# A change to a kernel

A Trainium2 kernel in raw Bass. Each change is traced through the code before it is run; then its result is given, and at the end why.

## The inputs

The reference program's inputs, by name, type and shape:

~~~text
x: float32 [32, 64, 256]
ctx_1024: float32 [32, 1601, 256]
mask_BxSxS2_ik1: int32 [32, 64, 1601]
L0_xattn_Wq: float32 [256, 256]
L0_xattn_bq: float32 [256]
L0_xattn_Wk: float32 [256, 256]
L0_xattn_bk: float32 [256]
L0_xattn_Wv: float32 [256, 256]
L0_xattn_bv: float32 [256]
L0_attn_Wq: float32 [256, 256]
L0_attn_bq: float32 [256]
L0_attn_Wk: float32 [256, 256]
L0_attn_bk: float32 [256]
L0_attn_Wv: float32 [256, 256]
L0_attn_bv: float32 [256]
L0_attn_Wo: float32 [256, 256]
L0_attn_bo: float32 [256]
L0_attn_dp_w1: float32 [256, 128]
L0_attn_dp_b1: float32 [128]
L0_attn_ln_g: float32 [128]
L0_attn_ln_b: float32 [128]
L0_attn_dp_w2: float32 [128, 1]
L0_attn_dp_b2: float32 [1]
L0_attn_g_w1: float32 [1, 16]
L0_attn_g_b1: float32 [16]
L0_attn_g_w2: float32 [16, 1]
L0_attn_g_b2: float32 [1]
L0_ffn_wqkv: float32 [24, 256]
L0_ffn_w1: float32 [8, 1408, 256]
L0_ffn_w2: float32 [8, 256, 704]
~~~

## The kernel

This version passes the check below. Parts that the changes do not touch are left out, as marked.

~~~python
from contextlib import ExitStack
import numpy as np
import concourse.bass as bass
from concourse import mybir
F32 = mybir.dt.float32
BF16 = mybir.dt.bfloat16
F16 = mybir.dt.float16
I32 = mybir.dt.int32
U32 = mybir.dt.uint32
ALU = mybir.AluOpType
ACT = mybir.ActivationFunctionType
AX = mybir.AxisListType
P = 128
B, S, D = 32, 64, 256
NK = 1601
H, DH = 16, 16
E, F, TOP = 8, 704, 2
DC = D // P
TOK = B * S
TILES = TOK // P
KT = -(-NK // P)
KROWS = [min(P, NK - P * t) for t in range(KT)]
KC = 4
PAIRS = H // 2
# ... lines 25 to 29 left out
DP = D // 2
GW = 16
FT = -(-F // P)
FROWS = [min(P, F - P * t) for t in range(FT)]
PARTS = ((0, 0), (0, 1), (1, 0))
# ... lines 35 to 41 stand in the diff
CH = 512
NCH = TOK // CH
NEWTON = 15
# ... lines 45 to 51 stand in the diff
NR = TOP * TILES * E
UN = FT // 2
VSCALE = 1024.0
WP = 2 * F
HOT = 4
N_IOTA = 16 * 10
KW = -(-NK // (4 * DC)) * DC
NKP = KC * KW
KUNITS = [(c + 2 * half, t) for half in range(2) for t in range(DC) for c in range(2)]
VU = -(-KT // 2)
MUNITS = 2 * PAIRS
KSPLIT = 2 * KW // P
def steps(text):
    return [(w.rstrip("0123456789"), int("0" + w.lstrip("ABCDEFGHIJKLMNOPQRSTUVWXYZ"))) for w in text.split()]
PE_ORDER = steps("K0 S0 S1 K1 K2 S2 K3 W0 M0 S3 W1 M1 K4 M2 S4 W2 M3 K5 S5 M4 K6 W3 M5 W4 K7 M6 S6 M7 S7 M8 V0 M9 S8 W5 M10 S9 W6 "
# ... lines 67 to 73 stand in the diff
def holders():
    uses = [(kind, n, (0, 1) if kind == "M" else (BANK[kind, n],)) for kind, n in PE_ORDER if kind in "KMVT"]
    held = {}
    for at, (kind, n, banks) in enumerate(uses):
# ... lines 78 to 88 left out
def after(eng, sem, n):
    if isinstance(n, int) and n <= 0:
        return
    eng.wait_ge(sem, n)
def program(nc, a, out):
    with ExitStack() as ctx:
        def sb(name, shape, dt=F32):
            return ctx.enter_context(nc.sbuf_tensor(name, shape, dt))
        def sem(name):
            return ctx.enter_context(nc.semaphore(name))
        score = ctx.enter_context(nc.psum_tensor("score", [P, 4, 512], F32))
# ... lines 100 to 106 stand in the diff
        ln_st = sb("ln_st", [P, TILES, 6])
        ln_mv = sb("ln_mv", [P, TILES, 2])
        ln_ve, ln_y, ln_t = (sb(f"ln_{w}", [P, TILES]) for w in ("ve", "y", "t"))
# ... lines 110 to 115 stand in the diff
        s_stats, s_mv, s_newton, s_xn = sem("ln_stats_done"), sem("ln_mv_done"), sem("newton_step_done"), sem("xn_ready")
        s_xt = sem("xn_turned")
# ... lines 118 to 133 left out
        with ExitStack() as c1:
            def sb1(name, shape, dt=F32):
                return c1.enter_context(nc.sbuf_tensor(name, shape, dt))
            wq = sb1("wq", [P, DC, D])
            wk = sb1("wk", [P, DC, D])
            wv = sb1("wv", [P, DC, D])
# ... lines 140 to 163 stand in the diff
            lift = sb1("lift", [P, 1])
            hold_v = sb1("hold_v", [P, 2])
# ... lines 166 to 188 stand in the diff
            pv_done = sem("pv_done")
# ... lines 190 to 197 stand in the diff
            N_CONSTS = 16 * len(CONSTS)
            def periods(eng, period):
                last = B // 2 - 1
# ... lines 201 to 208 left out
            def has_later(b):
                return not (isinstance(b, int) and b + 2 >= B)
            def chunk(n):
                return slice(KW * n, KW * n + KW)
            with nc.Block() as block:
                @block.sync
                def _(sp):
# ... lines 216 to 255 stand in the diff
                    def add(i):
                        pool.wait_ge(att_done, i * 4 + 4)
                        tile = x_all[:, bass.ds(i, 1), :].rearrange("p o d -> p (o d)")
# ... lines 259 to 262 left out
                    def low_part(b, j, kt):
                        u = (KT * j + kt) % 3
                        pool.wait_ge(exp_done, b * KT + (kt + 1))
# ... lines 266 to 279 left out
                    pool.tensor_tensor(x_all[:], x_all[:], bv[:].unsqueeze(1).to_broadcast([P, TILES, D]), ALU.add).then_inc(bv_added, 1)
                    pool.wait_ge(bv_added, 1)
                    periods(pool, period)
                    add(B // 2 - 1)
# ... lines 284 to 292 stand in the diff
                    dve.wait_ge(x_in, 16)
                    for t in range(TILES):
# ... lines 295 to 301 left out
                    dve.tensor_scalar(bks[:], bk[:], CSCALE, None, ALU.mult).then_inc(wp_ready, 1)
                    dve.wait_ge(wp_high, 2)
                    for w, parts in ((wk, wkp), (wv, wvp)):
                        dve.scalar_tensor_tensor(parts[:, 1], w[:], CSCALE, parts[:, 0], ALU.mult, ALU.subtract).then_inc(wp_ready, 1)
                    dve.wait_ge(wp_ready, 3)
                    for n in range(NCH):
                        for t in range(n * (CH // P), (n + 1) * (CH // P)):
                            after(dve, s_xt, DC * (t - 1))
                            dve.tensor_scalar(xn[:, t % 2, :], x_all[:, t, :], ln_mv[:, t, 0:1], ln_y[:, t:t + 1],
                                              ALU.subtract, ALU.mult).then_inc(s_xn, 1)
                        for t in range(DC):
                            cols = slice(CH * n, CH * n + CH)
# ... lines 314 to 319 stand in the diff
                        dve.wait_ge(v_done, b * VU + (u + 1))
                        parts = v[0:n, j, 2 * u:2 * u + tiles].rearrange("k t p z w -> k (t p) z w")
                        new = ring[0:n, BANK["V", u], 0:tiles * D].rearrange("p (h w) -> p h w", w=2 * DH)
                        dve.tensor_copy(parts[:, :, 0, 0:2 * DH], new).then_inc(vh_kept, 1)
                    def keep_vl(b, j, u):
# ... lines 325 to 329 left out
                        dve.tensor_tensor(parts[:, :, 1, 0:2 * DH], new, parts[:, :, 0, 0:2 * DH], ALU.subtract).then_inc(v_kept, 1)
                    def keep_kl(b, k):
                        c, t = KUNITS[k]
                        dve.wait_ge(kh_kept, b * KPROJ + (k + 1))
                        dve.scalar_tensor_tensor(kl[:, t, chunk(c)], ring[:, BANK["K", k], 0:KW], bks[:, t:t + 1], kh[:, t, chunk(c)],
                                                 ALU.add, ALU.subtract).then_inc(k_kept, 1)
                    def normalize(b, i, j):
                        dve.wait_ge(pv_done, b * KT + KT)
                        for jj in range(2):
# ... lines 339 to 344 left out
                            dve.reciprocal(rs[q, 0:WHOLE], two[:, :, 0, 2 * DH]).then_inc(rs_done, 1)
                            dve.reciprocal(rs[q, WHOLE:PAIRS], one[:, 2 * DH:PW]).then_inc(rs_done, 1)
                        dve.wait_ge(rs_done, b * 8 + 8)
                        for jj in range(2):
                            q = slice(S * jj, S * jj + S)
                            two = o_acc[q, 0:OUT[WHOLE]].rearrange("q (p z w) -> q p z w", z=2, w=PW)
                            dve.tensor_tensor(osum[q, 0:WHOLE], osum[q, 0:WHOLE], two[:, :, 1, DH * jj:DH * jj + DH], ALU.add).then_inc(osum_done, 1)
                        dve.wait_ge(osum_done, b * 2 + 2)
                        after(dve, x2_ready, i)
                        for jj in range(2):
                            q = slice(S * jj, S * jj + S)
                            dve.tensor_tensor(att[64 * j:64 * j + S, :].rearrange("q (p o d) -> q p o d", p=PAIRS, o=2)[:, :, jj],
                                              osum[q], rs[q].unsqueeze(2).to_broadcast([S, PAIRS, DH]), ALU.mult).then_inc(att_done, 1)
                    def maxima(b, j, n):
                        half, p = divmod(n, PAIRS)
# ... lines 360 to 388 stand in the diff
                            if kind == "N" and not (isinstance(b, int) and b < 1):
                                normalize(b - 1, i if j else i - 1, 1 - j)
                            elif kind == "KL" and do_b:
# ... lines 392 to 396 left out
                            elif kind == "VL" and do_b:
                                keep_vl(nb, nj, n)
                            elif kind == "SH" and do_b:
# ... lines 400 to 412 stand in the diff
                def _(act):
                    act.wait_ge(consts_in, N_CONSTS)
                    for w, parts in ((wk, wkp), (wv, wvp)):
                        act.activation(parts[:, 0], w[:], ACT.Copy, scale=CSCALE).then_inc(wp_high, 1)
# ... lines 417 to 423 left out
                    def keep_qh(n):
                        for t in range(DC):
                            act.wait_ge(q_done, DC * n + t + 1)
                            act.activation(qh_all[:, t, CH * n:CH * n + CH], ring[:, t, :], ACT.Identity, bias=bq[:, t:t + 1]).then_inc(qh_kept, 1)
                    act.wait_ge(wp_ready, 1)
                    for n in range(NCH):
                        for t in range(n * (CH // P), (n + 1) * (CH // P)):
                            at = P * t - CH * n
                            act.wait_ge(s_xt, DC * (t + 1))
                            after(act, q_done, DC * (n - 1))
                            act.activation(xw[:, n % 2, 0:DC, at:at + P],
                                           score[:, t % 2, 0:DC * P].rearrange("p (c k) -> p c k", c=DC),
                                           ACT.Copy).then_inc(s_xtc, 1)
                        keep_qh(n)
                    def keep_kh(b, k):
                        c, t = KUNITS[k]
                        after(act, stacked[k // (KPROJ // 2)], b * (16 * 12))
                        act.wait_ge(k_done, b * KPROJ + (k + 1))
                        act.activation(kh[:, t, chunk(c)], ring[:, BANK["K", k], 0:KW], ACT.Identity, bias=bks[:, t:t + 1]).then_inc(kh_kept, 1)
                    def exponentiate(b, j, kt):
                        n, u, slot = KROWS[kt], (KT * j + kt) % 3, (kt + j) % 2
                        act.wait_ge(st_done, b * KT + (kt + 1))
# ... lines 446 to 454 stand in the diff
                            if kind == "KH" and do_b:
                                keep_kh(b + 1, n)
                            elif kind == "E" and do_a:
                                exponentiate(b, j, n)
                            elif kind == "CH" and has_later(b):
                                high_context(b + 2, j, n)
                    periods(act, period)
                @block.tensor
                def _(pe):
                    pe.wait_ge(consts_in, N_CONSTS)
                    def turn_x(t):
                        pe.wait_ge(s_xn, t + 1)
                        after(pe, s_xtc, t - 1)
                        for c in range(DC):
                            pe.transpose(score[:, t % 2, P * c:P * c + P], xn[:, t % 2, P * c:P * c + P],
                                         ident[:]).then_inc(s_xt, 1)
                    for n in range(NCH):
                        for t in range(CH // P):
                            turn_x(n * (CH // P) + t)
                        pe.wait_ge(s_xtc, (n + 1) * (CH // P))
                        for t in range(DC):
                            after(pe, q_kept, DC * (n - 1) + t + 1)
                            for c in range(DC):
                                mm = pe.matmul(ring[:, t, :], wq[:, c, P * t:P * t + P], xw[:, n % 2, c, :],
                                               start=(c == 0), stop=(c == DC - 1))
                            mm.then_inc(q_done, 1)
                    def ring_free(b, kind, n):
                        for held, at, lap in HELD[kind, n]:
                            if held == "K":
                                after(pe, k_kept, (b - lap) * KPROJ + at + 1)
                            elif held == "M":
                                after(pe, m_read, (b - lap) * MUNITS + at + 1)
# ... lines 487 to 493 stand in the diff
                            pe.wait_ge(cl_ready, b * KC + KC)
                        ring_free(b, "K", k)
                        for cc in range(DC):
                            for z, y in PARTS:
                                mm = pe.matmul(ring[:, BANK["K", k], 0:KW], wkp[:, z, cc, P * t:P * t + P], cp[:, j, y, cc, chunk(c)],
                                               start=(cc == 0 and z == y), stop=(cc == DC - 1 and z == 1))
                        mm.then_inc(k_done, 1)
                    def project_v(b, j, u):
                        ring_free(b, "V", u)
                        for half in range(min(2, KT - 2 * u)):
                            kt = 2 * u + half
                            n = KROWS[kt]
                            for cc in range(DC):
                                for z, y in PARTS:
                                    mm = pe.matmul(ring[0:n, BANK["V", u], D * half:D * half + D], cp[:, j, z, cc, P * kt:P * kt + n], wvp[:, y, cc, :],
                                                   start=(cc == 0 and z == y), stop=(cc == DC - 1 and z == 1), skip_group_check=True)
                        mm.then_inc(v_done, 1)
                    def max_scores(b, j, n):
# ... lines 512 to 544 stand in the diff
                        pe.wait_ge(pl_ready, b * KT + (kt + 1))
                        if kt == 0:
                            pe.wait_ge(v_kept, (b + 1) * VU)
                            after(pe, att_done, b * 2)
                        for p in range(PAIRS):
                            high, low = ph[0:n, u, p, :], pl[0:n, u, p, :]
                            at, vv, last = OUT[p], v[0:n, j, kt, p], kt == KT - 1
                            if p < WHOLE:
                                pe.matmul(o_acc[:, at:at + 2 * PW], high, vv.rearrange("k z w -> k (z w)"),
                                          start=(kt == 0 and p == 0), stop=last, skip_group_check=True)
                            else:
                                for z in range(2):
                                    pe.matmul(o_acc[:, at:at + PW], high, vv[:, z, :], start=False, stop=last, skip_group_check=True)
# ... lines 558 to 566 stand in the diff
                            if kind == "S" and do_a:
                                scores_t(b, i, j, n)
                            elif kind == "W" and do_a:
# ... lines 570 to 578 left out
                    pe.wait_ge(init_done, N_INIT)
                    pe.wait_ge(wp_ready, 3)
                    pe.wait_ge(q_kept, DC * NCH)
                    periods(pe, period)
        with ExitStack() as c2:
            def sb2(name, shape, dt=F32):
                return c2.enter_context(nc.sbuf_tensor(name, shape, dt))
            wr = sb2("wr", [P, DC, 3 * E])
            mixed = sb2("mixed", [P, TILES, 3 * E])
            with ExitStack() as c3:
                def sb3(name, shape, dt=F32):
                    return c3.enter_context(nc.sbuf_tensor(name, shape, dt))
# ... lines 591 to 636 left out
                st3, mv3, xn3, turned, xnT_ready = ([sem(f"{n}{z}") for z in range(2)] for n in (
# ... lines 638 to 640 left out
                qb_ready = sem("head_queries_ready")
# ... lines 642 to 663 left out
                def units(eng, first, unit, end):
                    first()
                    def pair(i):
# ... lines 667 to 1018 left out
            before = c2.enter_context(nc.sbuf_tensor("before", [P, TOP, NR + E], BF16))
# ... lines 1020 to 1029 left out
            totb = c2.enter_context(nc.sbuf_tensor("totb", [P, TOP, P], BF16))
# ... lines 1031 to 1034 left out
            slot = c2.enter_context(nc.sbuf_tensor("slot", [P, 3, TOP * TILES], F32))
# ... lines 1036 to 1042 left out
            hot_lo = c2.enter_context(nc.sbuf_tensor("hot_lo", [P, TOP * TILES, P], F16))
            hot_v = c2.enter_context(nc.sbuf_tensor("hot_v", [P, TOP * TILES, 3, NH], F16))
# ... lines 1045 to 1048 left out
            w1p = c2.enter_context(nc.sbuf_tensor("w1p", [P, 2, DC, 2, WP], F16))
            w2p = c2.enter_context(nc.sbuf_tensor("w2p", [P, 2, 2, FT, D], F16))
            xs = c2.enter_context(nc.sbuf_tensor("xs", [P, 3, 2, D], F32))
            xp = c2.enter_context(nc.sbuf_tensor("xp", [P, 2, 2, DC, ST], F16))
            sil = c2.enter_context(nc.sbuf_tensor("sil", [P, 2, 2 * ST], F32))
            he = c2.enter_context(nc.sbuf_tensor("he", [P, 2, 2 * ST], F32))
            hep = c2.enter_context(nc.sbuf_tensor("hep", [P, 2, 2, FT, ST], F16))
# ... lines 1056 to 1069 left out
            with nc.Block() as block:
# ... lines 1071 to 1078 left out
                    def load(i, e):
                        j = i % 2
                        after(sp, ag_done, UN * (i - 1))
                        sp.dma_start(w1p[:, j].rearrange("p c z f -> p c (z f)"),
                                     wsp[e, 0:DC].rearrange("o c p z f -> p (o c) (z f)")).then_inc(w1_in[j], 16)
                        after(sp, y_done, i - 1)
                        whole = wsp[e, DC].rearrange("o p z f -> (o p) z f")
                        sp.dma_start(w2p[:, j, :, 0:FT - 1].rearrange("p z t d -> p z (t d)"), whole[:, :, 0:(FT - 1) * D]).then_inc(w2_in[j], 16)
                        for z in range(2):
                            sp.dma_start(w2p[0:FROWS[-1], j, z, FT - 1].rearrange("r (h f) -> r h f", h=2),
                                         whole[:, z, (FT - 1) * D:WP].rearrange("(r h) f -> r h f", h=2)).then_inc(w2_in[j], 16)
# ... lines 1090 to 1126 left out
                def _(dve):
# ... lines 1128 to 1166 left out
                    def place():
# ... lines 1168 to 1185 left out
                        for n in range(HOT):
                            part = slice(n * (TOP * TILES // HOT), (n + 1) * (TOP * TILES // HOT))
# ... lines 1188 to 1252 left out
                def _(act):
# ... lines 1254 to 1257 left out
                    def silu(i, u):
# ... lines 1259 to 1264 left out
                        else:
                            act.activation(sil[:, g % 2, 0:ST], score[:, b, 0:ST], ACT.Silu, scale=1.0 / WSCALE)
                            act.activation(sil[0:64, g % 2, ST:2 * ST], score[64:128, b, ST:2 * ST], ACT.Silu,
                                           scale=1.0 / WSCALE).then_inc(sil_done, 1)
# ... lines 1269 to 1290 left out
                def _(pe):
                    def turn_rows(i):
                        pe.wait_ge(xg_in[i % 3], 32 * (i // 3) + 32)
                        after(pe, xl_ready, i - 1)
                        for c in range(DC):
                            for half in range(2):
                                mm = pe.transpose(out2[i % 2][:, ST * c + P * half:ST * c + P * half + P], xs[:, i % 3, half, P * c:P * c + P], ident[:])
                        mm.then_inc(xt_done, 1)
                    def up(i, u):
# ... lines 1300 to 1302 left out
                        for bank, part, block in blocks if u < UN - 1 else blocks[0:3]:
                            at = slice(ST * part, ST * part + ST)
                            for c in range(DC):
                                for z, y in PARTS:
                                    mm = pe.matmul(score[:, 2 * (g % 2) + bank, at], w1p[:, i % 2, c, z, P * block:P * block + P], xp[:, i % 2, y, c, :],
                                                   start=(c == 0 and z == y), stop=(c == DC - 1 and z == 1), skip_group_check=True)
                        mm.then_inc(ag_done, 1)
                    def down(i):
# ... lines 1311 to 1313 left out
                        for half in range(2):
                            for p in range(FT):
                                w = FROWS[p]
                                for z, y in PARTS:
                                    mm = pe.matmul(s_ps[:, i % 2, D * half:D * half + D], hep[0:w, i % 2, z, p, P * half:P * half + P], w2p[0:w, i % 2, y, p, :],
                                                   start=(p == 0 and z == y), stop=(p == FT - 1 and z == 1), skip_group_check=True)
                        mm.then_inc(y_done, 1)
                    pe.wait_ge(pick_ready, TOP)
                    for n in range(TOP):
                        mm = pe.matmul(o_acc[:, P * n:P * n + P], pick[:, n].rearrange("p t e -> p (t e)"), ones16[:],
                                       start=True, stop=True, skip_group_check=True)
                    mm.then_inc(tot_done, 1)
                    pe.matmul(proj[:, 0:NR], upper[:], pick[:].rearrange("p k t e -> p (k t e)"), start=True, stop=False, skip_group_check=True)
                    pe.wait_ge(tot_kept, 1)
                    for n in range(TOP):
                        mm = pe.matmul(proj[:, 0:NR + E], totb[:, n], before[:, n], start=False, stop=(n == TOP - 1), skip_group_check=True)
                    mm.then_inc(rank_done, 1)
                    size = TOP * TILES // HOT
                    for n in range(TOP * TILES):
                        if n % size == 0:
                            pe.wait_ge(hot_ready, n // size + 1)
                        mm = pe.matmul(s_ps[:, 0, 0:3 * NH], hot_lo[:, n], hot_v[:, n].rearrange("p v h -> p (v h)"),
                                       start=(n == 0), stop=(n == TOP * TILES - 1))
                    mm.then_inc(inv_done, 1)
# ... lines 1338 to 1350 left out
def kernel(**inputs):
    from concourse import bacc
    from concourse.bass_utils import run_bass_kernel_spmd
    g = {k: np.asarray(w) for k, w in inputs.items()}
    def blocks(w):
# ... lines 1356 to 1363 stand in the diff
    run = np.arange(NR)
    earlier = (run[:, None] % E == run % E) & (run[:, None] // E < run // E)
    before = np.concatenate([earlier, run[:, None] % E == np.arange(E)], 1).reshape(TOP, P, NR + E).transpose(1, 0, 2)
# ... lines 1367 to 1370 left out
    arrays = {
        "x": g["x"].reshape(TOK, D),
        "ctxT": np.ascontiguousarray(g["ctx_1024"].transpose(0, 2, 1)),
        "mask": g["mask_BxSxS2_ik1"],
# ... lines 1375 to 1381 stand in the diff
        "dp_w1": blocks(g["L0_attn_dp_w1"]), "dp_b1": g["L0_attn_dp_b1"], "ln_g": g["L0_attn_ln_g"], "ln_b": g["L0_attn_ln_b"],
        "dp_w2": g["L0_attn_dp_w2"].reshape(DP), "dp_b2": g["L0_attn_dp_b2"], "g_w1": g["L0_attn_g_w1"].reshape(GW),
        "g_b1": g["L0_attn_g_b1"], "g_w2": g["L0_attn_g_w2"].reshape(GW), "g_b2": g["L0_attn_g_b2"],
# ... lines 1385 to 1392 left out
        "ident4": np.tile(np.eye(P), (1, 4)).reshape(P, 4, P).astype(mybir.dt.np(BF16)),
# ... lines 1394 to 1402 left out
~~~

## The check

Each version is built for the chip and then run in the instruction-level simulator with its race detector on. The run must end, and the outputs must be finite and agree with the reference within bounds. A version can fail by a data race, a semaphore race, a deadlock, NaN or inf, wrong values, a read of memory that it has not written, or a refusal by the build. The simulator fills memory that was never written with NaN and refuses most reads of bytes that still belong to an earlier tile.

## Change 1, to the kernel above

~~~diff
--- before.py
+++ after.py
@@ -35,7 +35,7 @@
 CSCALE = 16.0
 SSCALE = 1.0 / (D ** 0.5 * CSCALE)
 BIG = float(2.0 ** 100)
-LEAST = -1e29
+LEAST = -2e9
 EPS = 1e-5
 PIECES = DC + 1
 WSCALE = 64.0
@@ -45,7 +45,9 @@
 UH, UNITS = H // 2, 2 * TILES
 KPROJ = DC * KC
 STRIP = 2 * DH
-STACK = 3 * STRIP
+HALF = P // 2
+SHIFT = 32768.0
+QPB = CH // S
 ST = 256
 NT = (TOP * TOK + E * (ST - 1)) // ST
 NH = NT * ST // P
@@ -67,7 +69,7 @@
                  "M11 V1 M12 S10 M13 W7 W8 V2 W9 S11 M14 S12 W10 M15 V3 V4 V5 W11 W12 T V6")
 ACT_ORDER = steps("KH0 E0 E1 KH1 KH2 KH3 E2 E3 KH4 E4 KH5 CH0 CH1 KH6 E5 KH7 E6 E7 E8 E9 CH2 E10 E11 E12 CH3")
 POOL_ORDER = steps("L0 L1 L2 ADD L3 L4 CL0 L5 L6 CL1 L7 L8 L9 CL2 L10 L11 L12 CL3")
-DVE_ORDER = steps("KL0 N KL1 KL2 KL3 X0 X1 X2 KL4 X3 KL5 X4 KL6 X5 X6 KL7 X7 X8 VH0 X9 VL0 X10 X11 X12 VH1 X13 QB VL1 VH2 VL2 "
+DVE_ORDER = steps("KL0 N KL1 KL2 KL3 X0 X1 X2 KL4 X3 KL5 X4 KL6 X5 X6 KL7 X7 X8 VH0 X9 VL0 X10 X11 X12 VH1 X13 VL1 VH2 VL2 "
                   "X14 X15 SH VH3 VL3 VH4 VL4 VH5 VL5 SPR VH6 MP VL6")
 BANK = {("K", 0): 1, ("K", 1): 0, ("K", 2): 1, ("K", 3): 2, ("K", 4): 2, ("K", 5): 2, ("K", 6): 2, ("K", 7): 2,
         ("V", 0): 2, ("V", 1): 2, ("V", 2): 1, ("V", 3): 2, ("V", 4): 0, ("V", 5): 1, ("V", 6): 0, ("T", 0): 2}
@@ -100,7 +102,7 @@
         ring = ctx.enter_context(nc.psum_tensor("ring", [P, 3, 512], F32))
         o_acc = ctx.enter_context(nc.psum_tensor("o_acc", [P, 512], F32))
         s_ps, proj = ring[:, 0:2], ring[:, 2]
-        mt_ps = ring[64:64 + PAIRS, BANK["T", 0], 0:P]
+        mt_ps = ring[0:STRIP, BANK["T", 0], 0:S]
         x_all = sb("x_all", [P, TILES, D])
         ident = sb("ident", [P, P])
         xn = sb("xn", [P, 2, D])
@@ -110,6 +112,8 @@
         xn_d = nc.dram_tensor("xn_d", (TOK, D), F32).ap()
         acc_d = nc.dram_tensor("acc_d", (TOK + 2 * P, D), F32).ap()
         wsp = nc.dram_tensor("wsp", (E, PIECES, P, 2, WP), F16).ap()
+        q_d = nc.dram_tensor("q_d", (2, D, TOK), F16).ap()
+        qm_d = nc.dram_tensor("qm_d", (P, B, DC * 4 * S), F16).ap()
         xn_stored, acc_stored = sem("xn_stored"), sem("acc_stored")
         consts_in = sem("consts_in")
         x_in = sem("x_in")
@@ -140,24 +144,23 @@
             bq = sb1("bq", [P, DC])
             bk = sb1("bk", [P, DC])
             bv = sb1("bv", [P, D])
-            sel_q = sb1("sel_q", [P, 2, S], F16)
-            sel_m = sb1("sel_m", [64 + PAIRS, PAIRS])
-            qh_all, ql_all = sb1("qh_all", [P, DC, TOK], F16), sb1("ql_all", [P, DC, TOK], F16)
+            sel_q = sb1("sel_q", [P, 4])
+            sel_m = sb1("sel_m", [STRIP, PAIRS])
+            fold = sb1("fold", [P, S])
             cx = sb1("cx", [P, DC, NKP])
             cp = sb1("cp", [P, 2, 2, DC, NKP], F16)
             wkp, wvp = sb1("wkp", [P, 2, DC, D], F16), sb1("wvp", [P, 2, DC, D], F16)
             bks = sb1("bks", [P, DC])
             msk = sb1("msk", [P, NK], I32)
-            mbias = sb1("mbias", [P, NKP], BF16)
-            kaug = sb1("kaug", [64 + PAIRS, 2, NK], BF16)
-            qaug = sb1("qaug", [64 + PAIRS, PAIRS, P], BF16)
+            mbias = sb1("mbias", [P, 2, NKP], BF16)
+            delta = sb1("delta", [P, PAIRS * S], BF16)
             kh = sb1("kh", [P, DC, NKP], F16)
             kl = sb1("kl", [P, DC, NKP], F16)
-            kst = sb1("kst", [STACK, PAIRS, NK], F16)
+            kst = sb1("kst", [P, 2, PAIRS, NK], F16)
             v = sb1("v", [P, 2, KT, PAIRS, 2, PW], F16)
-            qh = sb1("qh", [P, 2, DC, 2, S], F16)
-            ql = sb1("ql", [P, 2, DC, 2, S], F16)
-            qst = sb1("qst", [STACK, 2, PAIRS, 2 * S], F16)
+            qm = sb1("qm", [P, 2, DC, 2, 2 * S], F16)
+            qst = sb1("qst", [P, 2, PAIRS, S], F16)
+            turned = sb1("turned", [STRIP, PAIRS, S], F16)
             pT = sb1("pT", [P, 3, PAIRS * 2 * S])
             ph = sb1("ph", [P, 3, PAIRS, 2 * S], F16)
             pl = sb1("pl", [P, 3, PAIRS, 2 * S], F16)
@@ -166,23 +169,29 @@
             junk = sb1("junk", [P, 2, 2, KW], BF16)
             mx = sb1("mx", [P, PAIRS, 2])
             m8 = sb1("m8", [P, PAIRS])
-            negm = sb1("negm", [P, PAIRS])
+            negm = sb1("negm", [P, STRIP])
             rs = sb1("rs", [P, PAIRS])
             osum = sb1("osum", [P, PAIRS, DH])
             att = sb1("att", [P, D])
             xw = pT[:, 0:2].rearrange("p s (c k) -> p s c k", c=DC)
+            lead = kst[:, 1].rearrange("p h k -> p (h k)")
+            qh_all = lead[:, 0:DC * TOK].rearrange("p (t n) -> p t n", t=DC)
+            ql_all = lead[:, DC * TOK:2 * DC * TOK].rearrange("p (t n) -> p t n", t=DC)
+            qblk = lead[:, 2 * DC * TOK:2 * DC * TOK + DC * 4 * CH].rearrange("p (b t g q) -> p b t g q", t=DC, g=4, q=S)
             ctx_in, ch_ready, cl_ready = sem("ctx_in"), sem("context_high_ready"), sem("context_low_ready")
             wp_high, wp_ready = sem("weights_high_parts"), sem("weight_parts_ready")
-            mask_in, mask_ready, kaug_in = sem("mask_in"), sem("mask_ready"), [sem(f"kaug_in{j}") for j in range(2)]
+            mask_in, mask_ready = sem("mask_in"), sem("mask_ready")
+            blocks_ready, qm_first, qm_rest, q_out = sem("block_queries_ready"), sem("qm_first_out"), sem("qm_rest_out"), sem("queries_out")
+            rows_in, qm_in, shift_in = sem("shift_rows_in"), sem("block_queries_in"), sem("shift_in")
             q_done, qh_kept, q_kept = sem("q_done"), sem("qh_kept"), sem("q_kept")
             init_done, N_INIT = sem("init_done"), 7
             k_done, kh_kept, k_kept = sem("k_done"), sem("kh_kept"), sem("k_kept")
             stacked = [sem(f"keys_stacked{j}") for j in range(2)]
-            qb_ready, qst_in = sem("block_queries_ready"), [sem(f"queries_stacked{j}") for j in range(2)]
+            qst_in = sem("queries_stacked")
             v_done, vh_kept, v_kept = sem("v_done"), sem("vh_kept"), sem("v_kept")
             m_done, m_read = sem("max_scores_done"), sem("max_scores_read")
             m8_done, negm_ready = sem("m8_done"), sem("negm_ready")
-            mt_done, qaug_ready = sem("maxima_turned"), sem("qaug_ready")
+            mt_done, turned_ready = sem("maxima_turned"), sem("turned_maxima_ready")
             st_done, exp_done, pl_ready = sem("scoreT_done"), sem("exp_done"), sem("weights_low_ready")
             bv_added = sem("bv_added")
             osum_done = sem("osum_done")
@@ -190,8 +199,8 @@
             rs_done, att_done = sem("rs_done"), sem("att_done")
             x2_ready = sem("x2_ready")
             CONSTS = [(ident[:], a["ident"]), (sel_q[:], a["sel_q"]),
-                      (sel_m[64:64 + PAIRS, :], a["sel_m"]),
-                      (qaug[0:64, :, :], a["delta"]),
+                      (sel_m[:], a["sel_m2"]), (fold[:], a["fold"]),
+                      (delta[:], a["delta"]),
                       (wq[:], a["xWqT"]), (wk[:], a["xWkT"]), (wv[:], a["xWvT"]),
                       (bq[:], a["xbq"]), (bk[:], a["xbk"]),
                       (bv[:], a["xbv"].partition_broadcast(P))]
@@ -216,40 +225,58 @@
                     sp.dma_start(x_all[:], a["x"].rearrange("(t p) d -> p t d", p=P)).then_inc(x_in, 16)
                     for dst, src in CONSTS:
                         sp.dma_start(dst, src).then_inc(consts_in, 16)
-                    def load(b):
+                    def store_queries(n):
+                        sp.wait_ge(blocks_ready, 4 * (n + 1))
+                        sp.dma_start(qm_d[:, n * QPB:n * QPB + QPB], qblk.rearrange("p b t g q -> p b (t g q)")).then_inc(qm_first if n == 0 else qm_rest, 16)
+                    def load(b, j):
                         after(sp, cl_ready, KC * b)
                         sp.dma_start(cx[:, :, 0:NK], a["ctxT"][bass.ds(b, 1)].rearrange("o (c p) k -> p (o c) k", p=P)).then_inc(ctx_in, 16)
                         after(sp, mask_ready, b)
                         for half in range(2):
                             sp.dma_start(msk[64 * half:64 * half + 64, :], a["mask"][bass.ds(b, 1)].rearrange("o q k -> (o q) k")).then_inc(mask_in, 16)
-                    def lay_mask(b, j):
+                    def load_block_queries(b, j):
+                        after(sp, m_done, MUNITS * (b - 1))
+                        sp.dma_start(qm[:, j].rearrange("p t g q -> p (t g q)"),
+                                     qm_d[:, bass.ds(b, 1)].rearrange("p o f -> p (o f)")).then_inc(qm_in, 16)
+                    def stack_queries(b, j):
                         after(sp, st_done, KT * (b - 1))
-                        sp.wait_ge(mask_ready, b + 1)
-                        sp.dma_start(kaug[0:64, j], mbias[0:64, 0:NK]).then_inc(kaug_in[j], 16)
-                    def stack_queries(b, j):
-                        sp.wait_ge(qb_ready, 2 * b + 2)
-                        for r in range(4):
-                            for z, src in enumerate((qh, ql, qh)):
-                                sp.dma_start(qst[STRIP * z:STRIP * z + STRIP, j].rearrange("p (t r) q -> p t r q", t=DC)[:, :, r],
-                                             src[STRIP * r:STRIP * r + STRIP, j].rearrange("p t a q -> p t (a q)")).then_inc(qst_in[j], 16)
-                    def stack_keys(b, part):
+                        for z, part in enumerate((0, 1, 0)):
+                            sp.dma_start(qst[z:P:4, j], q_d[part, :, bass.ds(b * S, S)].rearrange("(h i) q -> i h q", i=STRIP)).then_inc(qst_in, 16)
+                    def stack_keys(b, j, part):
                         cols = slice(0, 2 * KW) if part == 0 else slice(2 * KW, NK)
                         sp.wait_ge(k_kept, KPROJ * b + (KPROJ // 2 if part == 0 else KPROJ))
-                        after(sp, st_done, KT * b + (KSPLIT + 1 - KT if part == 0 else 0))
+                        after(sp, st_done, KT * (b - 1))
                         for r in range(4):
                             for z, src in enumerate((kh, kh, kl)):
-                                sp.dma_start(kst[STRIP * z:STRIP * z + STRIP].rearrange("p (t r) k -> p t r k", t=DC)[:, :, r, cols],
+                                sp.dma_start(kst[z:P:4, j].rearrange("i (t r) k -> i t r k", t=DC)[:, :, r, cols],
                                              src[STRIP * r:STRIP * r + STRIP, :, cols]).then_inc(stacked[part], 16)
+                    def shift_queries(b, j):
+                        sp.wait_ge(turned_ready, b + 1)
+                        sp.dma_start(qst[3:P:4, j], turned[:]).then_inc(shift_in, 16)
                     def period(b, i, j, do_a, do_b):
                         if has_later(b):
-                            load(b + 2)
+                            load(b + 2, j)
+                            load_block_queries(b + 2, j)
                         if do_b:
-                            lay_mask(b + 1, 1 - j)
                             stack_queries(b + 1, 1 - j)
-                            stack_keys(b + 1, 0)
-                            stack_keys(b + 1, 1)
+                            stack_keys(b + 1, 1 - j, 0)
+                            stack_keys(b + 1, 1 - j, 1)
+                            shift_queries(b + 1, 1 - j)
+                    shift_rows = a["shift_row"].partition_broadcast(STRIP)
                     sp.wait_ge(init_done, N_INIT)
-                    load(0)
+                    load(0, 0)
+                    sp.dma_start(kst[3:P:4, 0].rearrange("i h k -> i (h k)"), shift_rows).then_inc(rows_in, 16)
+                    for n in range(NCH):
+                        store_queries(n)
+                        if n == 0:
+                            sp.wait_ge(qm_first, 16)
+                            load_block_queries(0, 0)
+                    sp.wait_ge(q_kept, DC * NCH)
+                    for z, src in enumerate((qh_all, ql_all)):
+                        sp.dma_start(q_d[z].rearrange("(t p) n -> p t n", t=DC), src).then_inc(q_out, 16)
+                    sp.wait_ge(qm_rest, 16 * (NCH - 1))
+                    sp.wait_ge(q_out, 32)
+                    sp.dma_start(kst[3:P:4, 1].rearrange("i h k -> i (h k)"), shift_rows).then_inc(rows_in, 16)
                     periods(sp, period)
                 @block.gpsimd
                 def _(pool):
@@ -284,9 +311,9 @@
                 @block.vector
                 def _(dve):
                     dve.memset(cx[:, :, NK:NKP], 0.0).then_inc(init_done, 1)
-                    dve.memset(mbias[:, NK:NKP], -BIG).then_inc(init_done, 1)
+                    dve.memset(mbias[:, :, NK:NKP], -BIG).then_inc(init_done, 1)
                     dve.memset(hold_v[:], 0.0).then_inc(init_done, 1)
-                    dve.memset(kaug[64:64 + PAIRS], 1.0).then_inc(init_done, 1)
+                    dve.memset(negm[:], 0.0).then_inc(init_done, 1)
                     dve.memset(v[:, :, :, :, 0, 2 * DH:PW], CSCALE).then_inc(init_done, 1)
                     dve.memset(v[:, :, :, :, 1, 2 * DH:PW], 0.0).then_inc(init_done, 1)
                     dve.memset(lift[:], LIFT).then_inc(init_done, 1)
@@ -314,6 +341,14 @@
                             dve.wait_ge(qh_kept, DC * n + t + 1)
                             dve.scalar_tensor_tensor(ql_all[:, t, cols], ring[:, t, :], bq[:, t:t + 1], qh_all[:, t, cols],
                                                      ALU.add, ALU.subtract).then_inc(q_kept, 1)
+                        if n == 1:
+                            dve.wait_ge(qm_first, 16)
+                        elif n > 1:
+                            dve.wait_ge(qm_rest, 16 * (n - 1))
+                        for g in range(4):
+                            dve.tensor_scalar(qblk[:, :, :, g].rearrange("p b t q -> p t b q"),
+                                              qh_all[:, :, CH * n:CH * n + CH].rearrange("p t (b q) -> p t b q", q=S),
+                                              sel_q[:, g:g + 1], None, ALU.mult).then_inc(blocks_ready, 1)
                     def keep_vh(b, j, u):
                         n = KROWS[2 * u]
                         tiles = min(2, KT - 2 * u)
@@ -360,29 +395,27 @@
                         dve.wait_ge(m_done, b * MUNITS + (n + 1))
                         dve.memset(hold_v[:, n % 2:n % 2 + 1], 0.0)
                         dve.tensor_tensor_reduce(junk[:, n % 2], ring[:, 0:2, 0:KW],
-                                                 mbias[:, 2 * KW * half:2 * KW * half + 2 * KW].rearrange("p (c k) -> p c k", c=2),
+                                                 mbias[:, j, 2 * KW * half:2 * KW * half + 2 * KW].rearrange("p (c k) -> p c k", c=2),
                                                  1.0, -3e38, ALU.add, ALU.max, mx[:, p, half:half + 1]).then_inc(m_read, 1)
                     def shift(b):
                         dve.wait_ge(m_read, b * MUNITS + MUNITS)
                         dve.tensor_reduce(m8[:], mx[:], AX.X, ALU.max).then_inc(m8_done, 1)
                         dve.wait_ge(m8_done, b + 1)
-                        dve.tensor_scalar(negm[:], m8[:], LEAST, -1.0, ALU.max, ALU.mult).then_inc(negm_ready, 1)
+                        after(dve, mt_done, b)
+                        for jj in range(2):
+                            q = slice(S * jj, S * jj + S)
+                            dve.tensor_scalar(negm[q, DH * jj:DH * jj + PAIRS], m8[q], LEAST, -1.0 / SHIFT, ALU.max, ALU.mult).then_inc(negm_ready, 1)
                     def spread_shift(b):
                         dve.wait_ge(mt_done, b + 1)
-                        rows = slice(64, 64 + PAIRS)
-                        dve.tensor_tensor(qaug[rows], mt_ps.unsqueeze(1).to_broadcast([PAIRS, PAIRS, P]),
-                                          sel_m[rows].unsqueeze(2).to_broadcast([PAIRS, PAIRS, P]),
-                                          ALU.mult).then_inc(qaug_ready, 1)
+                        after(dve, shift_in, b * 16)
+                        dve.tensor_tensor(turned[:], mt_ps.unsqueeze(1).to_broadcast([STRIP, PAIRS, S]),
+                                          sel_m[:].unsqueeze(2).to_broadcast([STRIP, PAIRS, S]),
+                                          ALU.mult).then_inc(turned_ready, 1)
                     def prepare_mask(b, i, j):
                         dve.wait_ge(mask_in, 32 * b + 32)
-                        after(dve, m_read, MUNITS * b)
-                        after(dve, kaug_in[1 - j], 16 * (i + j))
-                        dve.tensor_scalar(mbias[:, 0:NK], msk[:], 1, -BIG, ALU.is_equal, ALU.mult).then_inc(mask_ready, 1)
-                    def prepare_queries(b, i, j):
-                        after(dve, qst_in[j], i * (16 * 12))
-                        for dst, src in ((qh, qh_all), (ql, ql_all)):
-                            dve.tensor_tensor(dst[:, j], src[:, :, bass.ds(b * S, S)].unsqueeze(2).to_broadcast([P, DC, 2, S]),
-                                              sel_q[:].unsqueeze(1).to_broadcast([P, DC, 2, S]), ALU.mult).then_inc(qb_ready, 1)
+                        after(dve, m_read, MUNITS * (b - 1))
+                        after(dve, st_done, KT * (b - 1))
+                        dve.tensor_scalar(mbias[:, j, 0:NK], msk[:], 1, -BIG, ALU.is_equal, ALU.mult).then_inc(mask_ready, 1)
                     def period(b, i, j, do_a, do_b):
                         nb, nj = b + 1, 1 - j
                         for kind, n in DVE_ORDER:
@@ -400,13 +433,10 @@
                                 shift(nb)
                             elif kind == "SPR" and do_b:
                                 spread_shift(nb)
-                            elif kind == "QB" and has_later(b):
-                                prepare_queries(b + 2, i + 1, j)
                             elif kind == "MP" and has_later(b):
                                 prepare_mask(b + 2, i + 1, j)
                     dve.wait_ge(q_kept, DC * NCH)
                     prepare_mask(0, 0, 0)
-                    prepare_queries(0, 0, 0)
                     periods(dve, period)
                     normalize(B - 1, B // 2 - 1, 1)
                 @block.scalar
@@ -446,9 +476,9 @@
                         held = 1 if j == 0 and kt < 2 else 2
                         after(act, pl_ready, b * KT + (kt - held))
                         after(act, pv_done, b * KT + (kt - held))
-                        scored = score[0:n, 2 * slot:2 * slot + 2].rearrange("p s k -> p (s k)")
-                        act.activation(pT[0:n, u], scored, ACT.Exp, bias=lift[0:n, 0:1], scale=SSCALE)
-                        act.activation(ph[0:n, u].rearrange("p h q -> p (h q)"), scored, ACT.Exp, bias=lift[0:n, 0:1],
+                        scored = score[0:n, 2 * slot:2 * slot + 2].rearrange("k a (h q) -> k a h q", q=S)
+                        act.activation(pT[0:n, u].rearrange("k (h a q) -> k a h q", a=2, q=S), scored, ACT.Exp, bias=lift[0:n, 0:1], scale=SSCALE)
+                        act.activation(ph[0:n, u].rearrange("k h (a q) -> k a h q", a=2), scored, ACT.Exp, bias=lift[0:n, 0:1],
                                        scale=SSCALE).then_inc(exp_done, 1)
                     def period(b, i, j, do_a, do_b):
                         for kind, n in ACT_ORDER:
@@ -487,7 +517,7 @@
                             elif held == "V":
                                 after(pe, v_kept, (b - lap) * VU + at + 1)
                             elif held == "T":
-                                after(pe, qaug_ready, (b - lap) + 1)
+                                after(pe, turned_ready, (b - lap) + 1)
                     def project_k(b, j, k):
                         c, t = KUNITS[k]
                         if k == 0:
@@ -512,33 +542,35 @@
                         half, p = divmod(n, PAIRS)
                         t, r = divmod(p, 4)
                         if n == 0:
-                            pe.wait_ge(qb_ready, b * 2 + 2)
+                            pe.wait_ge(qm_in, b * 16 + 16)
                         if r == 0:
                             pe.wait_ge(kh_kept, b * KPROJ + (KPROJ // 2 * half + DC * t + DC))
                         ring_free(b, "M", n)
-                        rows = slice(STRIP * r, STRIP * r + STRIP)
+                        rows = slice(HALF * (r // 2), HALF * (r // 2) + HALF)
                         for c in range(2):
-                            mm = pe.matmul(ring[:, c, 0:KW], qh[rows, j, t].rearrange("p a q -> p (a q)"),
+                            mm = pe.matmul(ring[:, c, 0:KW], qm[rows, j, t, r % 2],
                                            kh[rows, t, chunk(2 * half + c)], start=True, stop=True)
                         mm.then_inc(m_done, 1)
                     def scores_t(b, i, j, kt):
                         n, slot = KROWS[kt], (kt + j) % 2
                         rows = slice(P * kt, P * kt + n)
                         if kt == 0:
-                            pe.wait_ge(qaug_ready, b + 1)
-                            pe.wait_ge(kaug_in[j], i * 16 + 16)
-                            pe.wait_ge(qst_in[j], i * (16 * 12) + 16 * 12)
+                            pe.wait_ge(mask_ready, b + 1)
+                            pe.wait_ge(qst_in, b * 48 + 48)
+                            pe.wait_ge(shift_in, b * 16 + 16)
+                            pe.wait_ge(rows_in, 32)
                             pe.wait_ge(stacked[0], b * (16 * 12) + 16 * 12)
                         if kt == KSPLIT:
                             pe.wait_ge(stacked[1], b * (16 * 12) + 16 * 12)
                         after(pe, exp_done, b * KT + (kt - 1))
-                        for s in range(2):
-                            pe.matmul(score[0:n, 2 * slot + s, :], kaug[:, j, rows],
-                                      qaug[:, 4 * s:4 * s + 4, :].rearrange("p a q -> p (a q)"), start=True, stop=False,
+                        sides = [slice(HALF * side, HALF * side + HALF) for side in range(2)]
+                        for side, part in enumerate(sides):
+                            pe.matmul(score[0:n, 2 * slot + side, :], mbias[part, j, rows], delta[part, :], start=True, stop=False,
                                       skip_group_check=True)
                         for p in range(PAIRS):
-                            mm = pe.matmul(score[0:n, 2 * slot + p // 4, P * (p % 4):P * (p % 4) + P], kst[:, p, rows], qst[:, j, p, :],
-                                           start=False, stop=True, skip_group_check=True)
+                            for side, part in enumerate(sides):
+                                mm = pe.matmul(score[0:n, 2 * slot + side, S * p:S * p + S], kst[part, j, p, rows], qst[part, j, p, :],
+                                               start=False, stop=True, skip_group_check=True)
                         mm.then_inc(st_done, 1)
                     def values(b, j, kt):
                         n, u = KROWS[kt], (KT * j + kt) % 3
@@ -558,9 +590,9 @@
                             mm = pe.matmul(o_acc[:, at:at + PW], low, vv[:, 0, :], start=False, stop=last, skip_group_check=True)
                         mm.then_inc(pv_done, 1)
                     def turn_maxima(b):
-                        pe.wait_ge(negm_ready, b + 1)
+                        pe.wait_ge(negm_ready, 2 * b + 2)
                         ring_free(b, "T", 0)
-                        pe.matmul(mt_ps, negm[:], ident[:], start=True, stop=True, skip_group_check=True).then_inc(mt_done, 1)
+                        pe.matmul(mt_ps, negm[:], fold[:], start=True, stop=True, skip_group_check=True).then_inc(mt_done, 1)
                     def period(b, i, j, do_a, do_b):
                         nb, nj = b + 1, 1 - j
                         for kind, n in PE_ORDER:
@@ -1356,8 +1388,10 @@
         return np.ascontiguousarray(w.reshape(-1, P, w.shape[-1]).transpose(1, 0, 2))
     def column(w):
         return np.ascontiguousarray(w.reshape(-1, P).T)
-    pair = (np.arange(P)[:, None] // DH % 2 == np.arange(2)).astype(np.float32)
-    delta = np.tile(np.eye(S, dtype=np.float32)[:, None, :], (1, H, 1)).reshape(S, PAIRS, P)
+    block = (np.arange(P)[:, None] // DH % 4 == np.arange(4)).astype(np.float32)
+    sel_m2 = np.zeros((STRIP, PAIRS), np.float32)
+    sel_m2[0:PAIRS], sel_m2[DH:DH + PAIRS] = np.eye(PAIRS), np.eye(PAIRS)
+    delta = np.tile(np.eye(S, dtype=np.float32)[None, :, None, :], (2, 1, PAIRS, 1)).reshape(P, PAIRS * S)
     token = np.arange(P)
     seen = (token[:, None] // S == token // S) & (token[:, None] >= token)
     causal = np.where(seen, 0.0, -BIG).astype(np.float32)
@@ -1375,7 +1409,8 @@
         "xWqT": blocks(g["L0_xattn_Wq"].T), "xWkT": blocks(g["L0_xattn_Wk"].T), "xWvT": blocks(g["L0_xattn_Wv"].T),
         "xbq": column(g["L0_xattn_bq"]), "xbk": column(g["L0_xattn_bk"]), "xbv": g["L0_xattn_bv"],
         "ident": np.eye(P, dtype=np.float32),
-        "sel_q": np.repeat(pair[:, :, None], S, 2).astype(np.float16),
+        "sel_q": block, "sel_m2": sel_m2, "fold": np.tile(np.eye(S, dtype=np.float32), (2, 1)),
+        "shift_row": np.full(PAIRS * NK, SHIFT, np.float16),
         "sel_m": np.eye(PAIRS, dtype=np.float32),
         "aWq": blocks(g["L0_attn_Wq"]), "aWk": blocks(g["L0_attn_Wk"]), "aWv": blocks(g["L0_attn_Wv"]), "aWo": blocks(g["L0_attn_Wo"]),
         "abq": column(g["L0_attn_bq"]), "abk": column(g["L0_attn_bk"]), "abv": g["L0_attn_bv"], "abo": g["L0_attn_bo"],
~~~

### Trace

1. Hunks in order.
   - `LEAST` changes from -1e29 to -2e9.
   - `STACK` goes; `HALF`=64, `SHIFT`=32768 and `QPB`=512/64=8 arrive.
   - `QB` leaves `DVE_ORDER`.
   - `mt_ps` moves to partitions 0-31, 64 columns of ring bank 2.
   - DRAM `q_d` and `qm_d` are new.
   - `kst` becomes [128, 2, 8, 1601]. `mbias` gets two slots. `kaug`/`qaug` give way to `delta`. `qm`, `qst` and `turned` are new or reshaped.
   - `qh_all`, `ql_all` and `qblk` become views of `kst[:, 1]`.
   - The per-parity lists `kaug_in[j]` and `qst_in[j]` go. Single `qm_in`, `qst_in` and `shift_in` come, with one-off `rows_in`, `q_out`, `qm_first` and `qm_rest`.
   - SP gets query stores, loads, stacking and shift DMAs.
   - DVE, ACT and PE bodies follow the new layouts.
   - The host arrays follow.

2. Do the aliased views fit? `kst[:, 1]` holds 8*1601 = 12808 fp16 elements. `qh_all` takes 0..4096, `ql_all` 4096..8192 and `qblk` 8192..12288, with b = 4096/(2*4*64) = 8 = `QPB`. They fit.

3. Is the alias released before keys land there? SP waits `qm_rest` 16*(NCH-1) = 48 and `q_out` 32 before it writes `kst[3:P:4, 1]` and before `periods`. The last store followed `blocks_ready` 16, and the `q_d` stores followed `q_kept` 8. All reads of the views are finished, which `sp.wait_ge(q_out, 32)` and its neighbour close.

4. `qblk` is rewritten per chunk. DVE at n=1 waits `qm_first` 16, at n=2 `qm_rest` 16 and at n=3 `qm_rest` 32. Store n is issued only after `blocks_ready` 4(n+1), so only one store at a time is in flight.

5. Layout of the stacked operands. Partition 4i+z holds q parts (0,1,0) against keys (kh,kh,kl), with z=3 the shift. Source row h*32+i matches key index t*4+r. Partitions 0-63 hold i=0..15, which is one head of the pair. `negm[q, DH*jj:DH*jj+PAIRS]` times `fold` puts each head's negated maximum in rows 0-7 or 16-23, and `sel_m2` keeps the row of its own pair. The largest value, 2e9/32768 = 61035, is below fp16's 65504. The rounding error is common to all keys of a row. The arithmetic holds.

6. `qm` read: flat order is t, g(4), q, and `qm[rows, j, t, r % 2]` selects the two heads of pair r in its 64-row half. `block` zeroes the other rows, so this is right.

7. PSUM: `scores_t` sends row half 0 to bank 2*slot and half 1 to bank 2*slot+1. The Trainium skill's PSUM page warns about different row tiles in one bank; here the banks differ. In `max_scores` both row halves use ring banks 0-1 in turn, separated by `ring_free` for kind M.

8. First writes and counts. DVE does seven `init_done` memsets (cx, mbias, hold_v, negm, v, v, lift), matching `N_INIT` = 7. `negm`'s unused columns are zeroed. Each `qst` partition gets one of z=0..2 or the shift. `kst` row 3 mod 4 is covered by `rows_in` 32.

9. Space. The printed tiles change by about +25616 (kst) -16384 (qh_all, ql_all) -6404 (kaug) +3216 (mbias) and small items, roughly +4 KB per partition. The full total needs omitted lines and cannot be formed.

10. Deadlock? SP's `shift_queries(b+1)` ends period b and waits for DVE's `SPR`, which comes before `MP`. `MP` for b+2 needs the mask from SP's start of period b and `st_done` of batch b, which PE reaches at S12. No cycle shows.

11. Now the single DMA semaphores. `stacked`: can batch b+1's increments appear before PE's S0 of batch b waits 192(b+1)? `stack_keys(b+1, ·, 0)` needs `k_kept` of four K units of b+1. PE does K1-K3 of b+1 after S0 of b, and `keep_kh` also waits for b's `stacked`. Ordered.

12. `shift_in`: `spread_shift(b)` has `after(dve, shift_in, b * 16)` before `turned_ready`, so shift b is issued only after shift b-1 has landed. Ordered.

13. `qst_in`: PE at S0 of batch b waits `b * 48 + 48`. In SP's period b, `stack_queries(b+1)` issues three more DMAs on that semaphore. What precedes them? Take b=4:
   - `load(6)` waits `cl_ready` 24 (context of batch 5) and `mask_ready` 6 (mask of batch 5, made at the end of DVE's period 3);
   - `load_block_queries(6)` waits `m_done` 16*5 (maxima of batch 4, PE period 3);
   - `stack_queries(5)` waits `st_done` KT*4 (scores through batch 3);
   - `shift_queries(4)` waited `turned_ready` 5, from the maxima.

   None needs S0 of batch 4 to have passed or batch 4's `qst_in` to have reached 240. So batch 4's three stacking DMAs and batch 5's three can be in flight together on one count.

14. Does issue order on SP save it? The Trainium skill's DMA page says completion is not FIFO per issuing engine, and that two DMAs in flight sharing one semaphore let a wait be filled by the later one's early completions. So PE's wait for 240 can be met by batch 5's increments while part of batch 4's `qst` slot is unwritten. The removed code kept `qst_in[j]` per parity, so the alternate batch did not add to the count.

15. On SP's side `qm_in` has the same shape. PE's M0 of batch b waits `b * 16 + 16`. `load_block_queries(b+1)` waits only `m_done` MUNITS*b, the maxima of batch b-1, which needed `qm_in` 16b. Load b may still be in flight when load b+1 is issued. For b=1, load 2 has `after(sp, m_done, 16)`, batch 0's maxima; load 1 was issued a period earlier, and no wait on 32 precedes load 2. This is earlier in the run than step 13's middle trip, though `qst_in` likewise starts at batch 0 versus 1: `stack_queries(1)` has `st_done` 0.

16. Weighing. Layout, aliasing and arithmetic close. One wait, on `qst_in`, can be satisfied by increments of the following batch because nothing orders that batch's DMAs after the wait. The root is the count itself. The expected first report is a semaphore race. What remains uncertain is whether the detector treats one queue's DMAs as ordered, and the unformed space total.

Verdict before the run: it fails with a semaphore race (chance of passing: 22 in 100).

### Result

The version failed with a semaphore race.

~~~text
SemaphoreRace: SP (I-129) increments semaphore 133:queries_stacked from 48 to 64 and is not ordered after PE (I-2818)'s wait for it >= 48, which can be met by SP (I-91) (incremented it to 16), SP (I-92) (incremented it to 32), SP (I-93) (incremented it to 48) and also by SP (I-92) (incremented it to 32), SP (I-93) (incremented it to 48) and this update: on hardware the wait may pass after either.
~~~

## Trying a fix

Step 13 found this fault: PE's wait for 48 on `queries_stacked` counts batch 0's I-91, I-92 and I-93, while SP's I-129, batch 1's first stacking DMA, can raise the count to 64 unordered. Step 15's `qm_in` gets the same wait.

~~~diff
--- before.py
+++ after.py
@@ -236,8 +236,10 @@
                             sp.dma_start(msk[64 * half:64 * half + 64, :], a["mask"][bass.ds(b, 1)].rearrange("o q k -> (o q) k")).then_inc(mask_in, 16)
                     def load_block_queries(b, j):
+                        after(sp, qm_in, b * 16)
                         after(sp, m_done, MUNITS * (b - 1))
                         sp.dma_start(qm[:, j].rearrange("p t g q -> p (t g q)"),
                                      qm_d[:, bass.ds(b, 1)].rearrange("p o f -> p (o f)")).then_inc(qm_in, 16)
                     def stack_queries(b, j):
+                        after(sp, qst_in, b * 48)
                         after(sp, st_done, KT * (b - 1))
                         for z, part in enumerate((0, 1, 0)):
~~~

SP now sees every increment of the earlier batches before it issues the next ones, so each new increment is ordered after those that PE's wait counted. The awaited DMAs were issued earlier on SP, so no cycle arises, and no space is added. The shift, key and mask counts already have such an order. A wrong value or a fault resting on left-out lines may still show. Chance of passing: 80 in 100.

The patched version passed the check.

The run confirms that the patch removes the reported race; it was not run on a chip. The patch cures the fault, and gives up the overlap of one batch's query DMAs with the next batch's on each count. No run tested the `qm_in` hunk alone. For one shared count the preceding batch's landing is one sufficient order; separate counts, as in the removed `qst_in[j]`, need less.

## Why change 1 failed

An increment that a wait did not count is safe when it is ordered after the wait, or after the increments that the wait counted. Completion is not FIFO per issuing engine (the Trainium skill's DMA page). Before the change, `prepare_queries` waited for the old count of `qst_in[j]`, and `stack_queries` waited for its `qb_ready`.

The trace in hindsight. Steps 13 and 14 decided it, and the message bears them out at batch 0 instead of step 13's batch 4.

Step 11 argued only part 0 of `stacked`. For part 1, K7 stands before S6 (`KSPLIT` = 804 // 128 = 6) in `PE_ORDER`, so PE's order does not close it, but the wait in `keep_kh`, which step 11 mentions, does.

Step 15's second fault on `qm_in` is unconfirmed: no message named it. The patched version makes load b+1 wait until load b has landed. Step 9's space total was never formed, but the failing version reached the simulator and the patched version passed.

To carry over. Where successive batches share one semaphore, as after this merge of per-parity ones, check that the next batch's increments are ordered after the wait on the current batch, or after the increments which that wait counted; the order may come through a chain of waits on other engines.
